# A change to a kernel

A Trainium2 kernel in raw Bass. Each change is traced through the code before it is run; then its result is given, and at the end why.

## The inputs

The reference program's inputs, by name, type and shape:

~~~text
x: float32 [2, 512, 512]
ctx_2048: float32 [2, 1024, 512]
mask_BxS2_bk0: bool [2, 1024]
mask_BxS2_ff1: float32 [2, 1024]
L0_attn_Wq: float32 [512, 512]
L0_attn_Wk: float32 [512, 512]
L0_attn_Wv: float32 [512, 512]
L0_attn_Wo: float32 [512, 512]
L0_ffn_gate_weight: float32 [16, 512]
L0_ffn_e_score_correction_bias: float32 [16]
L0_ffn_gate_proj: float32 [16, 352, 512]
L0_ffn_up_proj: float32 [16, 352, 512]
L0_ffn_down_proj: float32 [16, 512, 352]
L0_ffn_shared_gate_w: float32 [704, 512]
L0_ffn_shared_up_w: float32 [704, 512]
L0_ffn_shared_down_w: float32 [512, 704]
L1_attn_w_in: float32 [3072, 512]
L1_attn_w_out: float32 [512, 2048]
L1_attn_rms_w: float32 [512]
L1_xattn_Wq: float32 [512, 512]
L1_xattn_bq: float32 [512]
L1_xattn_Wk: float32 [512, 512]
L1_xattn_bk: float32 [512]
L1_xattn_Wv: float32 [512, 512]
L1_xattn_bv: float32 [512]
L1_xattn_Wqf: float32 [64, 32]
L1_xattn_Wkf: float32 [64, 32]
L1_xattn_Wo: float32 [512, 512]
L1_xattn_bo: float32 [512]
L1_ffn_w_shared1: float32 [512, 352]
L1_ffn_w_shared2: float32 [352, 512]
L1_ffn_w1: float32 [8, 512, 352]
L1_ffn_w2: float32 [8, 352, 512]
L1_ffn_w_router: float32 [512, 8]
~~~

## The kernel

This version passes the check below. Parts that the changes do not touch are left out, as marked.

~~~python
from contextlib import ExitStack
import concourse.bass as bass
from concourse import mybir
F32 = mybir.dt.float32
F32R = mybir.dt.float32r
BF16 = mybir.dt.bfloat16
I32 = mybir.dt.int32
U8 = mybir.dt.uint8
ALU = mybir.AluOpType
ACT = mybir.ActivationFunctionType
AX = mybir.AxisListType
P = 128
B, T, D = 2, 512, 512
NTOK = B * T
NT = NTOK // P
TT = T // P
KD = D // P
SC = 1024
CT = SC // P
# ... lines 20 to 25 left out
class Signal:
    def __init__(self, sem):
        self.sem, self.value, self.by, self.planned, self.raised = sem, {}, {}, 0, {}
    def plan(self, key, by=1):
        assert key not in self.value, key
        self.planned += by
        self.value[key], self.by[key] = self.planned, by
    def after(self, *key):
        return self.sem, self.value[key]
    def up(self, *key):
        step = 16 if self.by[key] >= 16 else 1
        self.raised[key] = self.raised.get(key, 0) + step
        assert self.raised[key] <= self.by[key], key
        return self.sem, step
class Chain:
    def __init__(self, sem):
        self.sem, self.n = sem, 0
    def up(self):
        self.n += 1
        return self.sem, 1
    def now(self):
        return self.sem, self.n
class Kernel:
    def __init__(self, nc, t, ctx):
        self.nc, self.t, self.ctx = nc, t, ctx
        self.pe, self.act, self.dve, self.pool, self.sp = nc.tensor, nc.scalar, nc.vector, nc.gpsimd, nc.sync
        self.signals = {}
        self.d = Chain(ctx.enter_context(nc.semaphore("dve_chain")))
        self.g = Chain(ctx.enter_context(nc.semaphore("pool_chain")))
        self.bank = [ctx.enter_context(nc.psum_tensor(f"bank{i}", [P, 512], F32)) for i in range(8)]
    def event(self, name, stage=""):
# ... lines 57 to 62 left out
        self.ones, self.earlier = self.sb("ones", [P], BF16), self.sb("earlier", [P], BF16)
# ... lines 64 to 102 left out
    def sb(self, name, shape, dt=F32, scope=None):
        return (scope or self.ctx).enter_context(self.nc.sbuf_tensor(name, [P] + list(shape), dt))
# ... lines 105 to 111 left out
def low_part(dve, lo, src, hi, scale=None, bias=None):
    hi = hi.bitcast(F32)
    if bias is not None:
        return dve.scalar_tensor_tensor(out=lo, in0=src, scalar=bias, in1=hi, op0=ALU.add, op1=ALU.subtract)
    if scale is not None:
        return dve.scalar_tensor_tensor(out=lo, in0=src, scalar=scale, in1=hi, op0=ALU.mult, op1=ALU.subtract)
    return dve.tensor_tensor(lo, src, hi, ALU.subtract)
class Norm:
    def __init__(self, k, name, sb, y=None, rms=None, banks=None):
        self.k, self.name, self.rms, self.banks = k, name, rms, banks or [i % 4 for i in range(NT)]
        n, self.roots = NT, 1 if rms is None else 2
        self.stats, self.moments, self.var = k.stats, sb("moments", [n]), sb("var", [self.roots * n])
        self.inverse, self.u = sb("inv", [self.roots * n]), sb("u", [self.roots * n])
        self.inv = self.inverse[:, (self.roots - 1) * n:]
        self.y = [sb(f"y{i}", [D])[:, :] for i in range(4)] if y is None else y
        self.slots = min(n, len(self.y))
        self.s_y, self.s_t, self.s_hi, self.s_lo = (k.event(f"n_{x}") for x in ("y", "t", "hi", "lo"))
        self.s_shift, self.s_x, self.s_w = k.event("shift", "n"), k.event("moved", "n"), k.event("rms", "n")
        for i in range(n):
            for s in (self.s_y, self.s_t, self.s_hi, self.s_lo):
                s.plan((name, i))
        if rms is not None:
            self.w, self.ln, self.shift = sb("w", [KD]), sb("ln", [n]), sb("shift", [n])
            self.s_shift.plan((name,))
            self.s_x.plan((name,))
            self.s_w.plan((name,), 16)
# ... lines 138 to 285 left out
class Attention:
# ... lines 287 to 293 left out
    def __init__(self, k, name, w_qkv, w_out, heads, qtiles, hd, rotary=None, rms=None):
# ... lines 295 to 298 left out
        sb = lambda nm, shape, dt=F32: k.sb(f"{name}_{nm}", shape, dt, s)
        self.kt, self.vt, self.wt = qtiles, qtiles + 1, qtiles + 2
        self.WH, self.WL = sb("WH", [2 * qtiles + 2, KD, P], F32R), sb("WL", [2 * qtiles + 2, KD, P], F32R)
        self.raw = sb("raw", [2, KD, P])
# ... lines 303 to 312 left out
        self.top, self.total, self.inv = (sb(x, [self.SLOTS, 4]) for x in ("top", "total", "inv"))
# ... lines 314 to 320 left out
        self.queries = [qtiles - 1] + list(range(qtiles - 1))
# ... lines 322 to 370 left out
    def plan(self):
        k, N = self.k, self.name
        sig = lambda x: k.event(x, "a")
# ... lines 374 to 377 left out
        self.s_proj, self.s_vt, self.s_s, self.s_tp, self.s_av, self.s_out = map(sig, (
            "proj", "vt", "s", "tp", "av", "out"))
        self.s_whi, self.s_hi, self.s_vev, self.s_vhi, self.s_ex, self.s_phi, self.s_ohi, self.s_rhi = map(
            sig, ("whi", "hi", "vev", "vhi", "ex", "phi", "ohi", "rhi"))
# ... lines 382 to 401 left out
        freed, ring, self.staged = [[], []], 0, {}
# ... lines 403 to 462 left out
        up, dn = slice(0, hd), slice(hd, P)
# ... lines 464 to 471 left out
        e, N = self.k.sp, self.name
# ... lines 473 to 518 left out
        e, N = self.k.pool, self.name
# ... lines 520 to 557 left out
        e, N = self.k.pool, self.name
# ... lines 559 to 562 left out
        e, N = self.k.act, self.name
# ... lines 564 to 603 left out
        e, N = self.k.act, self.name
# ... lines 605 to 613 left out
        e, N = self.k.act, self.name
# ... lines 615 to 620 left out
        e, N = self.k.act, self.name
# ... lines 622 to 649 left out
        e, N, X = self.k.dve, self.name, self.k.X
# ... lines 651 to 701 left out
        e, N, s = self.k.dve, self.name, self.slot[x]
# ... lines 703 to 709 left out
        e, N, X = self.k.dve, self.name, self.k.X
# ... lines 711 to 739 left out
        e, N = self.k.pe, self.name
# ... lines 741 to 759 left out
        e, N, Q = self.k.pe, self.name, self.qtiles
# ... lines 761 to 799 left out
        e, N = self.k.pe, self.name
# ... lines 801 to 823 left out
        e, N, sl = self.k.pe, self.name, m % self.SLOTS
# ... lines 825 to 839 left out
        e, N = self.k.pe, self.name
# ... lines 841 to 861 left out
class Memory:
    HALF = CT // 2
    def __init__(self, k, ctxT, ctx_rows, mask):
        self.k, self.ctxT, self.rows, self.mask = k, ctxT, ctx_rows, mask
        self.scale = float(D) ** -0.5
        self.scope = s = ExitStack()
        sb = lambda nm, shape, dt=F32: k.sb(f"m_{nm}", shape, dt, s)
        self.craw, self.rraw = k.craw, sb("rraw", [CT, D])
        self.CH, self.CL = sb("CH", [KD, SC], F32R), sb("CL", [KD, SC], F32R)
        self.RH, self.RL = sb("RH", [CT, D], F32R), sb("RL", [CT, D], F32R)
        self.ma, self.mf = sb("ma", [B, SC], U8), sb("mf", [SC])
        self.mb, self.valid, self.ones = sb("mb", [B, SC], BF16), sb("valid", [B]), sb("ones", [P], BF16)
        self.E = [sb(f"E{i}", [SC]) for i in range(2)]
        self.PH, self.PL = [sb(f"PH{i}", [SC], F32R) for i in range(2)], [sb(f"PL{i}", [SC], F32R) for i in range(2)]
        self.top, self.total = sb("top", [NT, 2]), sb("total", [NT, 2])
        self.nb, self.inv = sb("nb", [NT]), sb("inv", [NT])
        self.norm = Norm(k, "m", lambda nm, shape: sb(f"n_{nm}", shape), banks=list(range(NT)))
        sig = lambda x: k.event(x, "m")
        self.s_mask, self.s_c0, self.s_c1, self.s_r = map(sig, ("mask", "c0", "c1", "r"))
        self.s_ones, self.s_mf, self.s_mb, self.s_clo_pool, self.s_rlo_pool = map(
            sig, ("ones", "mf", "mb", "clo_pool", "rlo_pool"))
        self.s_valid, self.s_clo_dve, self.s_rlo_dve = map(sig, ("valid", "clo_dve", "rlo"))
        self.s_chi, self.s_rhi, self.s_phi, self.s_ex = map(sig, ("chi", "rhi", "phi", "ex"))
        self.s_s, self.s_tp, self.s_out = map(sig, ("s", "tp", "out"))
        self.s_nb, self.s_plo, self.s_x = map(sig, ("nb", "plo", "x"))
        self.s_mask.plan((), 32)
        self.s_ones.plan(())
        for b in range(B):
            if b:
                self.s_c0.plan((b,), 16)
                self.s_c1.plan((b,), 16)
            self.s_r.plan((b,), 16)
            for s_ in (self.s_mf, self.s_mb, self.s_valid):
                s_.plan((b,))
            for kk in range(KD):
                self.s_chi.plan((b, kk))
                (self.s_clo_dve if self.on_dve(b, kk) else self.s_clo_pool).plan((b, kk))
            for c in range(CT):
                self.s_rhi.plan((b, c))
                (self.s_rlo_dve if c % 2 else self.s_rlo_pool).plan((b, c))
        for i in range(NT):
            for h in range(2):
                for s_ in (self.s_s, self.s_tp, self.s_phi, self.s_plo):
                    s_.plan((i, h))
                self.s_ex.plan((i, h))
            for s_ in (self.s_out, self.s_nb, self.s_x):
                s_.plan((i,))
    def on_dve(self, b, kk):
        return b == 1 and kk % 2 == 0
    def sp(self, entry):
# ... lines 912 to 916 left out
        for b in range(B):
            if b:
                e.wait_ge(*self.s_clo_pool.after(0, KD - 1))
                e.dma_start(self.craw[:, 0:2, :], self.ctxT[b, :, 0:2, :]).then_inc(*self.s_c0.up(b))
                e.dma_start(self.craw[:, 2:4, :], self.ctxT[b, :, 2:4, :]).then_inc(*self.s_c1.up(b))
            if b:
                e.wait_ge(*self.s_rlo_pool.after(0, CT - 2))
                e.wait_ge(*self.s_rlo_dve.after(0, CT - 1))
            e.dma_start(self.rraw[:, :, :], self.rows[b]).then_inc(*self.s_r.up(b))
# ... lines 926 to 947 left out
    def _context_low(self, e, b, which, event):
        for kk in which:
            e.wait_ge(*self.s_chi.after(b, kk))
            low_part(e, self.CL[:, kk, :], self.craw[:, kk, :], self.CH[:, kk, :]).then_inc(*event.up(b, kk))
    def _rows_low(self, e, b, which, event):
        for c in which:
            e.wait_ge(*self.s_rhi.after(b, c))
            low_part(e, self.RL[:, c, :], self.rraw[:, c, :], self.RH[:, c, :]).then_inc(*event.up(b, c))
    def act(self, entry):
# ... lines 957 to 964 left out
        for n in range(NT + 2):
            if n == TT:
                self._context_high(1)
            if 1 <= n <= NT:
                i = n - 1
                for h in range(2):
# ... lines 971 to 973 left out
                    e.activation(self.PH[i % 2][:, h * 512:h * 512 + 512], self.k.bank[4 + h][:, :], ACT.Copy).then_inc(
# ... lines 975 to 977 left out
            if n < NT:
# ... lines 979 to 981 left out
                for h in range(2):
                    e.activation(self.E[n % 2][:, h * 512:h * 512 + 512], self.k.bank[(2 * n + h) % 4][:, :], ACT.Exp,
                                 bias=self.nb[:, n:n + 1], scale=self.scale,
                                 accum_out=self.total[:, n, h:h + 1]).then_inc(*self.s_ex.up(n, h))
    def _context_high(self, b):
        e = self.k.act
        if b:
            e.wait_ge(*self.s_s.after(b * TT - 1, 1))
        for kk in range(KD):
# ... lines 991 to 994 left out
            e.activation(self.CH[:, kk, :], self.craw[:, kk, :], ACT.Copy).then_inc(*self.s_chi.up(b, kk))
    def _rows_high(self, b):
# ... lines 997 to 1000 left out
        for c in range(CT):
            e.activation(self.RH[:, c, :], self.rraw[:, c, :], ACT.Copy).then_inc(*self.s_rhi.up(b, c))
# ... lines 1003 to 1033 left out
    def _dve_top(self, n):
        e, d, nb = self.k.dve, self.k.d, self.nb[:, n:n + 1]
        for h in range(2):
            e.wait_ge(*self.s_s.after(n, h))
            e.tensor_reduce(self.top[:, n, h:h + 1], self.k.bank[(2 * n + h) % 4][:, :], AX.X, ALU.max).then_inc(*d.up())
        e.wait_ge(*d.now())
        e.tensor_reduce(nb, self.top[:, n, :], AX.X, ALU.max, negate=True).then_inc(*d.up())
        e.wait_ge(*d.now())
        e.tensor_scalar(nb, nb, self.scale, None, ALU.mult).then_inc(*self.s_nb.up(n))
    def _dve_weights(self, i):
        e, d, inv = self.k.dve, self.k.d, self.inv[:, i:i + 1]
        for h in range(2):
            a = slice(h * 512, h * 512 + 512)
            e.wait_ge(*self.s_phi.after(i, h))
            low_part(e, self.PL[i % 2][:, a], self.k.bank[4 + h][:, :], self.PH[i % 2][:, a]).then_inc(*self.s_plo.up(i, h))
# ... lines 1049 to 1088 left out
    def _pe_out(self, i, emptied):
        e, b, bk = self.k.pe, i // TT, 6 + i % 2
        if i % TT == 0:
            e.wait_ge(*self.s_rlo_pool.after(b, CT - 2))
            e.wait_ge(*self.s_rlo_dve.after(b, CT - 1))
# ... lines 1094 to 1096 left out
        product(e, self.k.bank[bk][:, :], [(self.PH[i % 2][:, c * P:(c + 1) * P], self.PL[i % 2][:, c * P:(c + 1) * P])
                                           for c in range(CT)],
                [(self.RH[:, c, :], self.RL[:, c, :]) for c in range(CT)]).then_inc(*self.s_out.up(i))
# ... lines 1100 to 1111 left out
    def _pe_scores(self, i, emptied):
        e, b, ts = self.k.pe, i // TT, slice(i * P, i * P + P)
        if i % TT == 0:
            e.wait_ge(*self.s_clo_pool.after(b, KD - 1))
            if b == 1:
                e.wait_ge(*self.s_clo_dve.after(b, 2))
        for h in range(2):
# ... lines 1119 to 1122 left out
                    [(self.CH[:, kk, a], self.CL[:, kk, a]) for kk in range(KD)], last=False)
            if i % TT == 0 and h == 0:
                e.wait_ge(*self.s_mb.after(b))
# ... lines 1126 to 1138 stand in the diff
        sb = lambda nm, shape, dt=F32: k.sb(f"{name}_{nm}", shape, dt, s)
        self.sb = sb
# ... lines 1141 to 1147 stand in the diff
        spare = [raw[:, a:a + D] for a in range(0, KD * cols - D + 1, D)] + [self.draw[:, c, :] for c in range(3)]
        self.back = [self.rows, spare + [sb(f"back{i}", [D])[:, :] for i in range(len(spare), NT)]]
        xb, ob = sb("xb", [self.XB * D]), sb("ob", [self.OB * D])
        self.xb, self.ob = ([x[:, i * D:(i + 1) * D] for i in range(n)] for x, n in ((xb, self.XB), (ob, self.OB)))
        self.scratch, self.taken = {"early": xb, "late": ob}, {"early": 0, "late": 0}
        self.XH, self.XL = sb("XH", [KD, P], F32R), sb("XL", [KD, P], F32R)
        self.gate = sb("gate", [INNER])
        self.HH, self.HL = sb("HH", [3, P], F32R), sb("HL", [3, P], F32R)
        self.rw, self.RH, self.RL = sb("rw", [KD, R]), sb("rh", [KD, R], F32R), sb("rl", [KD, R], F32R)
        self.bs, self.sc, self.den = sb("bs", [R]), sb("sc", [NT, R]), sb("den", [NT])
        self.chosen = sb("chosen", [NT + 1, R], BF16)
        self.idx = sb("idx", [top, NT], mybir.dt.uint32)
        self.wj = sb("wj", [top, NT])
        self.owner, self.ends = sb("owner", [64], mybir.dt.int32), sb("ends", [R + 2], mybir.dt.int32)
        self.norm = Norm(k, name, lambda nm, shape: sb(f"n_{nm}", shape), self.rows)
        self.steps = [("shared", 0, i) for i in range(NT)] + [("routed", None, i) for i in range(self.NR)] + [
            ("shared", x, i) for x in range(1, shared) for i in range(NT)]
        self.first, self.last = NT, NT + self.NR - 1
        self.groups = 4 if bias is not None else 1
        self.experts = [0] + [shared + g * (R // self.groups) + x for x in range(R // self.groups)
                              for g in range(self.groups)] + list(range(1, shared))
        self.plan()
# ... lines 1170 to 1173 left out
        at = self.taken[where]
# ... lines 1175 to 1188 left out
    def in_turn(self, a):
        return a.rearrange("p t (g s) -> p t s g", g=self.groups)
    def turns(self, a):
        return a.rearrange("p t (s g) -> p t s g", g=self.groups)
    def plan(self):
        k, N = self.k, self.name
        sig = lambda x: k.event(x, "f")
        self.s_router, self.s_bias = sig("router"), sig("bias")
# ... lines 1197 to 1203 stand in the diff
        self.s_got = [[sig(f"got{x}_{i}") for i in range(NT)] for x in range(2)]
        self.s_passed = sig("passed")
        self.s_rlo, self.s_shifted, self.s_chosen, self.s_place, self.s_idx, self.s_owner, self.s_ends = map(
            sig, ("rlo", "shifted", "chosen", "place", "idx", "owner", "ends"))
        self.s_xlo, self.s_hid, self.s_htlo, self.s_ev, self.s_x = map(sig, ("xlo", "hid", "htlo", "ev", "x"))
        self.s_across, self.s_turned = sig("across"), sig("turned")
        self.s_logits, self.s_pos, self.s_xt, self.s_g, self.s_u, self.s_ht, self.s_out = map(
            sig, ("logits", "pos", "xt", "g", "u", "ht", "out"))
        self.s_router.plan((N,), 16)
        if self.bias is not None:
# ... lines 1214 to 1216 left out
        for s_ in (self.s_rhi, self.s_rlo, self.s_logits, self.s_prob, self.s_chosen, self.s_pos, self.s_place,
                   self.s_owner, self.s_ends):
            s_.plan((N,))
# ... lines 1220 to 1232 stand in the diff
        for w in range(self.UB + 1, W + 1):
            self.s_passed.plan((N, w))
            if w == (W - 1 if self.shared > 1 else min(self.R - self.top + 4, W)):
                self.s_passed.plan((N, "early", 0))
            if w == (W - 1 if self.shared > 1 else W):
                self.s_passed.plan((N, "early", 1))
        for j in range(self.top):
# ... lines 1240 to 1258 left out
        self.ahead = 2 if self.shared > 1 else 0
        first = min(2, self.top)
        self.order = [(j, i) for j in range(first) for i in range(NT)] + [
            (j, i) for b in range(B) for j in range(first, self.top) for i in range(b * TT, b * TT + TT)]
        self.adds = [x for x in self.order if x[0] >= self.ahead]
        for j, i in self.adds:
# ... lines 1265 to 1273 stand in the diff
        e.dma_start(self.rw[:, :, :], self.router.rearrange("(k p) n -> p k n", p=P)).then_inc(*self.s_router.up(N))
        if self.bias is not None:
            e.dma_start(self.bs[:, :], self.bias.rearrange("(a n) -> a n", a=1).broadcast_to([P, self.R])).then_inc(
                *self.s_bias.up(N))
        for n in range(self.first - 2, self.last + 3):
            i = n + 2 - self.first
            if i < self.NR:
                if i < self.top:
# ... lines 1282 to 1291 left out
    def sp_landed(self):
        e, N = self.k.sp, self.name
        e.wait_ge(*self.s_ev.after(N, self.last))
        for t in range(self.OB):
            i = self.NR - self.OB + t
            e.wait_ge(*self.s_kept[i % self.OB].after(N, i))
# ... lines 1298 to 1312 stand in the diff
        m.then_inc(*self.s_dlo.up(N, 0))
        self._load_down(1)
        for w in (1, 2):
            self._up(w)
            self._down(w)
        for j in range(self.top):
# ... lines 1319 to 1321 left out
            for i in range(NT):
                e.indirect_dma_start(out=self.k.table[0:self.NR * P, :],
                                     out_offset=bass.IndirectOffsetOnAxis(ap=self.idx[:, j, i:i + 1], axis=0),
                                     in_=self.rows[i], in_offset=None).then_inc(*self.s_sent[j].up(N))
# ... lines 1326 to 1358 left out
    def _gather_early(self, j):
        e, N, W = self.k.pool, self.name, len(self.experts)
        if j:
            e.wait_ge(*self.s_ulo.after(N, W - 1))
            e.wait_ge(*self.s_dlo.after(N, W - 1))
        reg = self.k.pool_registers[4]
        self._load_bounded(e, self.k.pool_loaded[0:1], [reg], self.ends[0:1, self.R + j:self.R + j + 1])
        e.wait_ge(self.s_ev.sem, reg)
        e.sem_inc(*self.s_passed.up(N, "early", j))
# ... lines 1368 to 1371 left out
        for reg, x in zip(to, loaded):
# ... lines 1373 to 1382 left out
    def _gather(self, j, i):
        self.k.pool.indirect_dma_start(
            out=self.back[j % 2][i], out_offset=None, in_=self.k.table[0:self.NR * P, :],
            in_offset=bass.IndirectOffsetOnAxis(ap=self.idx[:, j, i:i + 1], axis=0)).then_inc(
# ... lines 1387 to 1389 left out
    def _load_up(self, w):
        e, N = self.k.pool, self.name
        if w:
            e.wait_ge(*self.s_ulo.after(N, w - 1))
        e.dma_start(self.uraw[:, :, :], self.w_up[self.experts[w]]).then_inc(*self.s_up.up(N, w))
# ... lines 1395 to 1397 left out
    def _load_down(self, w):
        e, N, x = self.k.pool, self.name, self.experts[w]
        if w:
            e.wait_ge(*self.s_dlo.after(N, w - 1))
        e.dma_start(self.draw[:, 0:2, :], self.w_down[x, 0:256, :].rearrange("(k p) n -> p k n", p=P)).then_inc(
            *self.s_down.up(N, w))
        e.dma_start(self.draw[0:96, 2, :], self.w_down[x, 256:INNER, :]).then_inc(*self.s_down.up(N, w))
    def _up(self, w):
        e, N, b = self.k.pool, self.name, self.buffer(w)
        e.wait_ge(*self.s_up.after(N, w))
        e.tensor_copy(self.UH[:, b, :, :], self.uraw[:, :, :]).then_inc(*self.s_uhi.up(N, w))
        e.wait_ge(*self.s_uhi.after(N, w))
        low_part(e, self.UL[:, b, :, :], self.uraw[:, :, :], self.UH[:, b, :, :]).then_inc(*self.s_ulo.up(N, w))
        if w + 1 < len(self.experts):
            self._load_up(w + 1)
    def _down(self, w):
        e, N, b = self.k.pool, self.name, self.down_buffer(w)
# ... lines 1415 to 1417 left out
        m.then_inc(*self.s_dhi.up(N, w))
        e.wait_ge(*self.s_dhi.after(N, w))
        for half in self.halves():
            m = self._down_low(w, half)
        m.then_inc(*self.s_dlo.up(N, w))
        if w + 1 < len(self.experts):
            self._load_down(w + 1)
    def act(self, entry):
        e, N, bank = self.k.act, self.name, self.k.bank
        e.wait_ge(*entry)
        e.wait_ge(*self.s_router.after(N))
        e.activation(self.RH[:, :, :], self.rw[:, :, :], ACT.Copy).then_inc(*self.s_rhi.up(N))
        self.norm.act(then=self._act_first)
        self._act_logits(1)
        if self.bias is not None:
            e.wait_ge(*self.s_logits.after(N))
            e.activation(self.sc[:, :, :], self._logits(), ACT.Sigmoid).then_inc(*self.s_prob.up(N))
        else:
            e.wait_ge(*self.s_shifted.after(N))
            e.activation(self.sc[:, :, :], self.sc[:, :, :], ACT.Exp).then_inc(*self.s_prob.up(N))
# ... lines 1438 to 1452 left out
    def _act_logits(self, b):
        e, N = self.k.act, self.name
        e.wait_ge(*self.s_across.after(N, b))
        e.activation(self.ob[b][0:self.R, :], self.k.bank[4 + b][0:self.R, :], ACT.Copy).then_inc(*self.s_turned.up(N, b))
    def _act_rows(self, i):
        e, N = self.k.act, self.name
        e.wait_ge(*self.s_xt.after(N, i))
        if i >= 1:
            e.wait_ge(*(self.s_u if self.gated else self.s_g).after(N, self.first + i - 1))
# ... lines 1462 to 1471 stand in the diff
            e.wait_ge(*self.s_down.after(N, 0))
            ps, ks = self.halves()[i - KD]
            e.activation(self.DH[ps, db, ks, :], self.draw[ps, ks, :], ACT.Copy).then_inc(*self.s_dhi_act.up(N, i - KD))
# ... lines 1475 to 1479 left out
    def dve(self, entry):
        e, N, X, bank = self.k.dve, self.name, self.k.X, self.k.bank
        e.wait_ge(*entry)
        e.wait_ge(*self.s_rhi.after(N))
        low_part(e, self.RL[:, :, :], self.rw[:, :, :], self.RH[:, :, :]).then_inc(*self.s_rlo.up(N))
        e.memset(self.chosen[:, NT, :], 0.0).then_inc(*self.k.d.up())
        self.norm.dve()
# ... lines 1487 to 1494 stand in the diff
                self._dve_rows(0)
            if n < len(self.steps) and self.gated:
                e.wait_ge(*self.s_gate.after(N, n))
# ... lines 1498 to 1521 left out
    def _some(self, steps, n):
        for _ in range(n):
            next(steps, None)
    def _dve_rows(self, i):
        e, N = self.k.dve, self.name
# ... lines 1527 to 1530 left out
        e, N, X = self.k.dve, self.name, self.k.X
# ... lines 1532 to 1543 left out
        e, N, X = self.k.dve, self.name, self.k.X
# ... lines 1545 to 1552 left out
    def _ranks(self, v, same, before, ge, top):
# ... lines 1554 to 1569 left out
        e.tensor_scalar(before, before, 0.5 - top, None, ALU.is_ge).then_inc(*d.up())
# ... lines 1571 to 1576 left out
    def _largest(self, v, above):
        e, d, R, top = self.k.dve, self.k.d, self.R, self.top
        best, nth, both = self.banked(0, 384, [NT, 8]), self.banked(7, 256, [NT, R]), self.banked(7, 384, [NT, R])
        of, equal = self.scratched("of", "early", [NT]), self.scratched("equal", "early", [NT, R])
        each = lambda a: a.rearrange("p (t a) -> p t a", a=1).broadcast_to([P, NT, R])
        e.wait_ge(*d.now())
        for i in range(NT):
            e.max(out=best[:, i, :], in_=v[:, i, :]).then_inc(*d.up())
            yield
        least = best[:, :, top - 1:top].broadcast_to([P, NT, R])
        e.wait_ge(*d.now())
        e.tensor_tensor(above, v, least, ALU.is_gt).then_inc(*d.up())
        yield
        e.tensor_tensor(equal, v, least, ALU.is_equal).then_inc(*d.up())
        yield
        e.wait_ge(*d.now())
        e.tensor_reduce(of, above, AX.X, ALU.add).then_inc(*d.up())
        yield
        self._sums(nth, equal)
        yield
        e.wait_ge(*d.now())
        e.tensor_tensor(nth, nth, each(of), ALU.add).then_inc(*d.up())
        yield
        e.wait_ge(*d.now())
# ... lines 1601 to 1609 stand in the diff
        late = lambda name, shape: self.scratched(name, "late", shape)
# ... lines 1611 to 1617 stand in the diff
        e.memset(self.go[:, :, 0:1], 0.0).then_inc(*d.up())
        yield
        kept = self.taken["early"]
        if self.bias is not None:
            G, TOPG, factor = self.groups, 2, 2.5
            S_ = R // G
            bs, cb, gb = self.banked(0, 144, [R]), self.banked(0, 160, [NT, R]), self.banked(0, 288, [NT, G])
            ch, pair, gs = early("ch", [NT, R]), early("pair", [NT * G, 6]), early("gs", [NT, G])
            gt, before = early("gt", [NT * G, S_]), self.banked(0, 320, [NT, G])
            ge = [early(f"ge{i}", [NT, G]) for i in range(2)]
# ... lines 1628 to 1634 stand in the diff
                                ALU.add).then_inc(*d.up())
                yield
            flat = lambda a: a.rearrange("p t (g s) -> p (t g) s", g=G)
# ... lines 1638 to 1647 left out
            group = yield from self._ranks(gs, gb, before, ge, TOPG)
            gf = group.rearrange("p t g -> p (t g)")
            e.wait_ge(*d.now())
# ... lines 1651 to 1657 stand in the diff
            e.wait_ge(*self.s_logits.after(N))
            e.tensor_reduce(mx, lg, AX.X, ALU.max).then_inc(*d.up())
            yield
            e.wait_ge(*d.now())
            e.tensor_tensor(sc, lg, each(mx), ALU.subtract).then_inc(*self.s_shifted.up(N))
            yield
            e.wait_ge(*self.s_prob.after(N))
            rest = self.banked(0, 144, [NT])
            e.tensor_reduce(rest, sc, AX.X, ALU.add).then_inc(*d.up())
            yield
            e.wait_ge(*d.now())
            e.reciprocal(rest, rest).then_inc(*d.up())
            yield
# ... lines 1671 to 1683 stand in the diff
        self._sums(nth, mine)
        yield
        order = late("order", [NT, R])
        e.wait_ge(*d.now())
        e.tensor_tensor(order, nth, mine, ALU.mult).then_inc(*d.up())
        yield
        more, tiles, below = early("more", [R, 7]), self.banked(0, 480, [R]), early("below", [R, R])
        end, before, place = late("end", [R]), early("before", [R]), late("place", [NT, R])
# ... lines 1692 to 1733 left out
        e.tensor_tensor(self.turns(share), self.in_turn(sc), self.turns(mine), ALU.mult).then_inc(*d.up())
# ... lines 1735 to 1761 left out
    def _tables(self, end, ones, count):
        e, d, N, R, NR = self.k.dve, self.k.d, self.name, self.R, self.NR
        past = ones[:, :, :].rearrange("p n r -> p (n r)").bitcast(BF16).rearrange("p (n r) -> p n r", r=R)
        e.tensor_scalar(self.ends[0:1, 0:R], end[0:1, :], float(self.s_out.value[N, NT - 1]), None, ALU.add).then_inc(
# ... lines 1766 to 1785 left out
    def pe(self, entry):
        e, N, bank = self.k.pe, self.name, self.k.bank
# ... lines 1788 to 1792 left out
        emptied.update({4 + b: self.s_turned.after(N, b) for b in range(B)})
        emptied[7] = self.s_place.after(N)
        at = {}
        for n in range(len(self.steps) + 1):
            if n == self.first:
                self._pe_down(n - 1, at, emptied)
# ... lines 1799 to 1805 stand in the diff
            if n >= 1 and n != self.first:
                self._pe_down(n - 1, at, emptied)
            if n < len(self.steps):
                e.wait_ge(*(self.s_hid if self.gated else self.s_gate).after(N, n))
                e.wait_ge(*emptied[1])
                for c, (r0, rows) in enumerate(ITILES):
                    m = e.transpose(bank[1][0:rows, c * P:(c + 1) * P], self.gate[:, r0:r0 + rows], self.k.ident[:, :])
# ... lines 1813 to 1815 left out
        e, N = self.k.pe, self.name
# ... lines 1817 to 1824 left out
        e, N, R = self.k.pe, self.name, self.R
# ... lines 1826 to 1833 left out
    def _pe_turn_logits(self, b):
        e, N, R = self.k.pe, self.name, self.R
# ... lines 1836 to 1839 left out
        if b == B - 1:
            m.then_inc(*self.s_logits.up(N))
    def _pe_places(self, emptied):
        e, N, R = self.k.pe, self.name, self.R
# ... lines 1844 to 1846 left out
        e.wait_ge(*self.s_chosen.after(N))
# ... lines 1848 to 1851 left out
        e.matmul(out, self.k.ones[:, :], self.chosen[:, NT:, :].broadcast_to([P, NT + 1, R]), start=False, stop=True).then_inc(*self.s_pos.up(N))
        emptied[0] = self.s_place.after(N)
    def _weights_at(self, n, at):
        e, N = self.k.pe, self.name
        kind, x, i = self.steps[n]
        if kind == "shared":
            w = 0 if x == 0 else len(self.experts) - 1
            if i == 0:
                e.wait_ge(*self.s_ulo.after(N, w))
# ... lines 1861 to 1865 left out
        if i % 8 == 0:
            m = min(8, self.NR - i)
            self._load_bounded(e, self.k.pe_loaded[0:m], self.k.pe_registers[i // 8 % 2][0:m], self.owner[0:1, i:i + m])
# ... lines 1869 to 1875 stand in the diff
        self._weights_at(n, at)
        buf = at[n][1]
        if kind == "shared":
# ... lines 1879 to 1891 left out
    def _pe_down(self, n, at, emptied):
        e, N, bk = self.k.pe, self.name, self.out_bank(n)
        kind, x, i = self.steps[n]
        reg, _, buf = at[n]
        if reg is None:
            if i == 0:
                e.wait_ge(*self.s_dlo.after(N, 0 if x == 0 else len(self.experts) - 1))
        else:
            e.wait_ge(self.s_dlo.sem, reg)
# ... lines 1901 to 1904 left out
        product(e, self.k.bank[bk][:, :], [(self.HH[0:rows, c, :], self.HL[0:rows, c, :])
                                           for c, (_, rows) in enumerate(ITILES)],
                [(flat(self.DH[0:rows, buf, c, :]), flat(self.DL[0:rows, buf, c, :]))
                 for c, (_, rows) in enumerate(ITILES)]).then_inc(*self.s_out.up(N, n))
# ... lines 1909 to 1914 left out
class Linear:
    HN, HD, FD = 16, 32, 64
    G, VA, NP = P // 32, 33, 8
    PAIRS = {5: (0, 1, 2), 6: (3, 4, 5), 7: (6, 7)}
    def __init__(self, k, t, free):
        self.k, self.t, self.free = k, t, free
        HN, HD, FD, VA, NP = self.HN, self.HD, self.FD, self.VA, self.NP
        self.scope = s = ExitStack()
        sb = lambda nm, shape, dt=F32: k.sb(f"lin_{nm}", shape, dt, s)
# ... lines 1924 to 1930 left out
        self.raw = sb("raw", [KD, D])
# ... lines 1932 to 1952 left out
        sig = lambda x: k.event(x, "l")
        self.s_w, self.s_small, self.s_fr, self.s_ctx, self.s_am, self.s_bo = map(
            sig, ("w", "small", "fr", "ctx", "am", "bo"))
        self.s_frz, self.s_zero, self.s_flo, self.s_wlo_pool, self.s_clo_pool = map(
            sig, ("frz", "zero", "flo", "wlo", "clo_pool"))
# ... lines 1958 to 1960 left out
        self.s_wlo_dve, self.s_clo_dve, self.s_klo, self.s_v, self.s_kf, self.s_vlo, self.s_kflo = map(
            sig, ("wlo_dve", "clo_dve", "lo", "v", "kf", "vlo", "kflo"))
# ... lines 1963 to 1965 left out
        self.s_q, self.s_qf, self.s_read, self.s_ot, self.s_out = map(sig, ("g", "u", "s", "ot", "out"))
# ... lines 1967 to 2017 left out
    def weights(self, x, kk, a):
# ... lines 2019 to 2030 left out
    def sp(self, entry):
# ... lines 2032 to 2046 left out
        for b in range(B):
            for h in range(2):
# ... lines 2049 to 2052 left out
                if h == 0:
                    if b:
                        e.wait_ge(*self.s_kf.after(b - 1, CT - 1, 1))
# ... lines 2056 to 2068 left out
    def pool(self, entry):
# ... lines 2070 to 2079 left out
        for x in "kq":
            e.wait_ge(*self.s_fhi.after(x))
            low_part(e, self.F[x][1][:, :], self.FR[x][:, :], self.F[x][0][:, :]).then_inc(*self.s_flo.up(x))
# ... lines 2083 to 2092 left out
    def _weights_low(self, e, x, event):
        for kk in range(KD):
            if self.on_pool(x, kk) == (event is self.s_wlo_pool):
                e.wait_ge(*self.s_whi.after(x, kk))
                hi, lo = self.weights(x, kk, slice(0, D))
                low_part(e, lo, self.raws(x)[:, kk, :], hi).then_inc(*event.up(x, kk))
    def _context_low(self, e, b, h, which, event):
        hs = slice(h * 512, h * 512 + 512)
        for kk in which:
            e.wait_ge(*self.s_chi.after(b, h, kk))
            low_part(e, self.CL[:, kk, hs], self.craw[kk], self.CH[:, kk, hs]).then_inc(*event.up(b, h, kk))
    def act(self, entry):
        e, bank = self.k.act, self.k.bank
# ... lines 2106 to 2110 left out
        for b in range(B):
            if b:
                self._context_high(b, 0, range(KD))
            for i in range(CT):
# ... lines 2115 to 2119 left out
                if i % 4 == 0:
                    for c in range(KD):
                        e.wait_ge(*self.s_k.after(b, i // 4, c))
                        e.activation(self.KH[:, c, :], bank[c][:, :], ACT.Identity, bias=self.bk[:, c:c + 1]).then_inc(
# ... lines 2124 to 2170 left out
        for kk in which:
# ... lines 2172 to 2182 left out
        for kk in which:
            e.activation(self.CH[:, kk, h * 512:h * 512 + 512], self.craw[kk], ACT.Copy).then_inc(
                *self.s_chi.up(b, h, kk))
    def dve(self, entry):
        e, d, bank, X = self.k.dve, self.k.d, self.k.bank, self.k.X
        HD, VA = self.HD, self.VA
# ... lines 2189 to 2194 left out
        for b in range(B):
# ... lines 2196 to 2198 left out
            for i in range(CT):
# ... lines 2200 to 2207 left out
                if i % 4 == 0:
                    for c in range(KD):
                        e.wait_ge(*self.s_khi.after(b, i // 4, c))
                        low_part(e, self.KL[:, c, :], bank[c][:, :], self.KH[:, c, :], bias=self.bk[:, c:c + 1]).then_inc(
# ... lines 2212 to 2224 left out
        for b in range(B):
            for c in range(KD + 1):
                if c < KD:
                    e.wait_ge(*self.s_qhi.after(b, c))
                    low_part(e, self.KL[:, c, :], bank[c % 2][:, :], self.KH[:, c, :], bias=self.bq[:, c:c + 1]).then_inc(
# ... lines 2230 to 2253 left out
    def _sums_low(self):
        e, FD, VA = self.k.dve, self.FD, self.VA
        for h in range(2):
            ps, es = slice(h * FD, (h + 1) * FD), slice(h * VA, (h + 1) * VA)
            e.wait_ge(*self.s_kvhi.after(h))
            low_part(e, self.kvL[ps, :, es], self.acc[ps, :, es], self.kvH[ps, :, es]).then_inc(*self.s_kvlo.up(h))
    def _values_and_features(self, b, i):
        e, bank = self.k.dve, self.k.bank
        before = (b, i - 1) if i else (b - 1, CT - 1)
# ... lines 2263 to 2274 left out
        low_part(e, self.vHL[i % 2][:, 1, :, :], self.v[:, :, :], self.vHL[i % 2][:, 0, :, :]).then_inc(
            *self.s_vlo.up(b, i))
        for c in range(2):
            fs = slice(c * 512, c * 512 + 512)
            e.wait_ge(*self.s_kfhi.after(b, i, c))
            low_part(e, self.kfL[i % 2][:, fs], self.kf[:, fs], self.kfH[i % 2][:, fs]).then_inc(
# ... lines 2281 to 2297 left out
        e, bank = self.k.pe, self.k.bank
# ... lines 2299 to 2329 left out
    def _pe_keys(self, b, h, emptied):
# ... lines 2331 to 2335 left out
        for c in range(KD):
            if c in emptied:
                e.wait_ge(*emptied[c])
            for kk in range(KD):
                if b == 0 and h == 0 and c == 0:
                    e.wait_ge(*self.s_clo_dve.after(0, 0, kk))
# ... lines 2342 to 2345 left out
    def _pe_values_and_features(self, b, i, emptied):
        e, bank = self.k.pe, self.k.bank
# ... lines 2348 to 2352 left out
        product(e, bank[4][:, :], [(self.CH[:, kk, a], self.CL[:, kk, a]) for kk in range(KD)],
                [self.weights("v", kk, slice(0, D)) for kk in range(KD)]).then_inc(*self.s_vp.up(b, i))
# ... lines 2355 to 2368 left out
    def _pe_contract(self, b, i, emptied):
        e, bank, VA = self.k.pe, self.k.bank, self.VA
        e.wait_ge(*self.s_vlo.after(b, i))
        e.wait_ge(*self.s_kflo.after(b, i, 1))
        for r, ps in self.PAIRS.items():
# ... lines 2374 to 2378 left out
            for d, p in enumerate(ps):
                fs, at = slice(p * P, p * P + P), d * 4 * VA
                both = self.vHL[i % 2][:, :, 2 * p:2 * p + 2, :].rearrange("p x h e -> p x (h e)")
# ... lines 2382 to 2390 left out
    def _pe_query(self, b, c, emptied):
        e, r = self.k.pe, c % 2
        e.wait_ge(*emptied[r])
        product(e, self.k.bank[r][:, :], [self.weights("q", kk, slice(c * P, c * P + P)) for kk in range(KD)],
                [(self.k.YH[:, kk, b * T:b * T + T], self.k.YL[:, kk, b * T:b * T + T])
                 for kk in range(KD)]).then_inc(*self.s_q.up(b, c))
# ... lines 2397 to 2430 left out
    def _pe_project(self, b, i, emptied):
# ... lines 2432 to 2434 left out
            e.wait_ge(*self.s_wlo_pool.after("o", KD - 1))
        e.wait_ge(*self.s_olo.after(b, i))
        e.wait_ge(*emptied[r])
# ... lines 2438 to 2443 stand in the diff
def program(nc, t):
    with ExitStack() as ctx:
        k = Kernel(nc, t, ctx)
# ... lines 2447 to 2457 left out
        rows = lambda x: x.rearrange("b (t p) d -> p (b t) d", p=P)
        for i, s in enumerate(s_in):
            k.sp.dma_start(k.X[:, 2 * i:2 * i + 2, :], rows(t["x"])[:, 2 * i:2 * i + 2, :]).then_inc(*s.up())
# ... lines 2461 to 2470 left out
        k.context_ahead(t["ctxT"])
        entry = None
        stages = (
# ... lines 2474 to 2485 stand in the diff
            stage.pool(entry)
            stage.act(entry)
            if entry is None:
                stage.dve(entry, loaded)
            else:
                stage.dve(entry)
            stage.pe(entry)
# ... lines 2493 to 2496 left out
        for i in range(NT):
            k.sp.wait_ge(*stage.done(i))
            k.sp.dma_start(rows(t["out"])[:, i:i + 1, :], k.X[:, i:i + 1, :]).then_inc(*s_end.up())
# ... lines 2500 to 2516 left out
    q, kk, v, o = (i[f"L0_attn_W{x}"].T for x in "qkvo")
# ... lines 2518 to 2521 left out
    kk, v = w[:, 2048:2560], w[:, 2560:]
# ... lines 2523 to 2532 left out
    up = np.stack(two(i["L0_ffn_shared_up_w"]) + list(i["L0_ffn_up_proj"]))
# ... lines 2534 to 2564 left out
~~~

## The check

Each version is built for the chip and then run in the instruction-level simulator with its race detector on. The run must end, and the outputs must be finite and agree with the reference within bounds. A version can fail by a data race, a semaphore race, a deadlock, NaN or inf, wrong values, a read of memory that it has not written, or a refusal by the build. The simulator fills memory that was never written with NaN and refuses most reads of bytes that still belong to an earlier tile. The race detector takes semaphore waits and drains, with what follows from them, as order. Queue order serves between TensorE's matmuls and transposes, except in the row-tile case below; on another engine it does not order a compute instruction's write after an earlier compute instruction's read, whatever the distance. It also counts as data races, when nothing orders them, two engines on one PSUM bank and 32-partition quadrant, reads included; two matmuls from different row tiles of one tiling mode into one bank and quadrant; and two Pool instructions in which different Q7 cores both read or both write the same 16 partitions, the cores being counted from each operand's start partition. A wait on an engine's compute instruction covers its earlier compute instructions. Most reads of SBUF or PSUM bytes last written under another tensor's name are refused, padding included.

## Change 1, to the kernel above

~~~diff
--- before.py
+++ after.py
@@ -1126,13 +1126,17 @@
             e.matmul(self.k.bank[bk][:, :], self.ones[:, :], self.mb[:, b, a], start=False, stop=True).then_inc(
                 *self.s_s.up(i, h))
             emptied[bk] = self.s_ex.after(i, h)
+    def freed(self):
+        raw = [self.s_clo_pool.after(B - 1, KD - 1), self.s_clo_dve.after(B - 1, KD - 2)]
+        rows = [self.s_rlo_pool.after(B - 1, CT - 2), self.s_rlo_dve.after(B - 1, CT - 1)]
+        return {"raw": raw, "draw": rows, "weights": [self.s_s.after(NT - 1, 1)]}
     def end(self):
         self.scope.close()
         return self.s_x.after(NT - 1)
 class Mixture:
     XB, OB, UB, DB = 3, 2, 3, 3
-    def __init__(self, k, name, w_up, w_down, routed, shared, gated, router, bias, top):
-        self.k, self.name, self.w_up, self.w_down = k, name, w_up, w_down
+    def __init__(self, k, name, w_up, w_down, routed, shared, gated, router, bias, top, freed, turn, apart=0):
+        self.k, self.name, self.w_up, self.w_down, self.freed, self.turn = k, name, w_up, w_down, freed, turn
         self.R, self.shared, self.gated, self.router, self.bias, self.top = routed, shared, gated, router, bias, top
         self.NR = (top * NTOK + routed * (P - 1)) // P
         self.scope = s = ExitStack()
@@ -1141,7 +1145,10 @@
         R, cols = routed, INNER * (2 if gated else 1)
         self.cols = cols
         self.uraw, self.draw = sb("uraw", [KD, cols]), sb("draw", [3, D])
-        self.UH, self.UL = sb("UH", [self.UB, KD, cols], F32R), sb("UL", [self.UB, KD, cols], F32R)
+        self.UH = sb("UH", [self.UB, KD, cols], F32R)
+        if apart:
+            sb("apart", [apart])
+        self.UL = sb("UL", [self.UB, KD, cols], F32R)
         self.DH, self.DL = sb("DH", [self.DB, 3, D], F32R), sb("DL", [self.DB, 3, D], F32R)
         self.rows = [sb(f"row{i}", [D])[:, :] for i in range(NT)]
         raw = self.uraw[:, :, :].rearrange("p k n -> p (k n)")
@@ -1197,7 +1204,7 @@
         self.s_up, self.s_down = sig("up"), sig("down")
         self.s_xin = [sig(f"x_in{i}") for i in range(self.XB)]
         self.s_kept = [sig(f"kept{i}") for i in range(self.OB)]
-        self.s_uhi_act, self.s_dhi_act, self.s_rhi, self.s_prob = map(sig, ("uhi_act", "dhi_act", "rhi", "prob"))
+        self.s_dhi_act, self.s_rhi, self.s_prob = map(sig, ("dhi_act", "rhi", "prob"))
         self.s_xhi, self.s_gate, self.s_hthi = map(sig, ("xhi", "gate", "hthi"))
         self.s_uhi, self.s_ulo, self.s_dhi, self.s_dlo = map(sig, ("uhi", "ulo", "dhi", "dlo"))
         self.s_sent = [sig(f"sent{j}") for j in range(6)]
@@ -1220,13 +1227,11 @@
         for b in range(B):
             self.s_across.plan((N, b))
             self.s_turned.plan((N, b))
-        for kk in range(KD):
-            self.s_uhi_act.plan((N, kk))
         for i in range(2):
             self.s_dhi_act.plan((N, i))
         for w in range(len(self.experts)):
             self.s_up.plan((N, w), 16)
-            for s_ in (self.s_ulo, self.s_dlo) + ((self.s_uhi, self.s_dhi) if w else ()):
+            for s_ in (self.s_ulo, self.s_dlo, self.s_uhi) + ((self.s_dhi,) if w else ()):
                 s_.plan((N, w))
             self.s_down.plan((N, w), 32)
         W = len(self.experts)
@@ -1265,9 +1270,9 @@
             self.s_x.plan((N, j, i))
         self.added = {}
     def buffer(self, w):
-        return (self.s_ulo.value[self.name, w]) % self.UB
+        return (self.s_ulo.value[self.name, w] + self.turn) % self.UB
     def down_buffer(self, w):
-        return (self.s_dlo.value[self.name, w]) % self.DB
+        return (self.s_dlo.value[self.name, w] + self.turn) % self.DB
     def sp(self, entry):
         e, N = self.k.sp, self.name
         e.wait_ge(*entry)
@@ -1298,15 +1303,17 @@
             e.sem_inc(*self.s_ev.up(N, "landed", t))
     def pool(self, entry):
         e, N, W = self.k.pool, self.name, len(self.experts)
+        for x in self.freed["raw"]:
+            e.wait_ge(*x)
+        self._load_up(0)
+        for x in self.freed["draw"]:
+            e.wait_ge(*x)
+        self._load_down(0)
+        for x in self.freed["weights"]:
+            e.wait_ge(*x)
+        self._up(0)
         e.wait_ge(*entry)
-        self._load_up(0)
-        self._load_down(0)
         e.wait_ge(*self.norm.s_y.after(N, NT - 1))
-        for kk in range(KD):
-            e.wait_ge(*self.s_uhi_act.after(N, kk))
-            m = low_part(e, self.UL[:, self.buffer(0), kk, :], self.uraw[:, kk, :], self.UH[:, self.buffer(0), kk, :])
-        m.then_inc(*self.s_ulo.up(N, 0))
-        self._load_up(1)
         for i, half in enumerate(self.halves()):
             e.wait_ge(*self.s_dhi_act.after(N, i))
             m = self._down_low(0, half)
@@ -1462,10 +1469,7 @@
         e.activation(self.XH[:, :, :], self.k.bank[0][:, :].rearrange("p (c t) -> p c t", c=KD), ACT.Copy).then_inc(
             *self.s_xhi.up(N, i))
     def _act_first(self, i):
-        e, N, b, db = self.k.act, self.name, self.buffer(0), self.down_buffer(0)
-        if i < KD:
-            e.wait_ge(*self.s_up.after(N, 0))
-            e.activation(self.UH[:, b, i, :], self.uraw[:, i, :], ACT.Copy).then_inc(*self.s_uhi_act.up(N, i))
+        e, N, db = self.k.act, self.name, self.down_buffer(0)
         if i == TT:
             self._act_logits(0)
         if KD <= i < KD + 2:
@@ -1487,8 +1491,7 @@
         routing = self._route()
         adds, done = self.adds, 0
         self.x_last = {}
-        if self.bias is None:
-            self._some(routing, 4)
+        self._some(routing, 4 if self.bias is None else 10)
         for n in range(len(self.steps) + 1):
             if n == self.first:
                 self._evict(n - 1)
@@ -1601,9 +1604,7 @@
         e.scalar_tensor_tensor(out=both, in0=nth, scalar=float(top), in1=equal, op0=ALU.is_le,
                                op1=ALU.mult).then_inc(*d.up())
         yield
-        e.wait_ge(*d.now())
-        e.tensor_tensor(above, above, both, ALU.add).then_inc(*d.up())
-        yield
+        return both
     def _route(self):
         e, d, N, R = self.k.dve, self.k.d, self.name, self.R
         early = lambda name, shape: self.scratched(name, "early", shape)
@@ -1611,7 +1612,7 @@
         den, sc, lg = self.den[:, :], self.sc[:, :, :], self._logits()
         each = lambda a: a.rearrange("p (t a) -> p t a", a=1).broadcast_to([P, NT, R])
         self.go, chosen = self.banked(7, P, [NT, R]), early("chosen", [NT, R])
-        e.wait_ge(*self.s_logits.after(N))
+        e.wait_ge(*(self.s_logits if self.bias is None else self.s_prob).after(N))
         e.memset(self.go, 1.0).then_inc(*d.up())
         yield
         e.wait_ge(*d.now())
@@ -1628,7 +1629,6 @@
             e.wait_ge(*self.s_bias.after(N))
             e.tensor_copy(bs, self.bs[:, :]).then_inc(*d.up())
             yield
-            e.wait_ge(*self.s_prob.after(N))
             e.wait_ge(*d.now())
             for to in (cb, ch):
                 e.tensor_tensor(to, sc, bs.rearrange("p (a r) -> p a r", a=1).broadcast_to([P, NT, R]),
@@ -1651,7 +1651,7 @@
             e.tensor_tensor(gt, c4, gf.rearrange("p (n a) -> p n a", a=1).broadcast_to([P, NT * G, S_]),
                             ALU.mult).then_inc(*d.up())
             yield
-            yield from self._largest(gt.rearrange("p (t g) s -> p t (g s)", g=G), chosen)
+            level = yield from self._largest(gt.rearrange("p (t g) s -> p t (g s)", g=G), chosen)
         else:
             factor = 1.0
             mx = early("mx", [NT])
@@ -1671,13 +1671,14 @@
             e.wait_ge(*d.now())
             e.tensor_tensor(sc, sc, each(rest), ALU.mult).then_inc(*d.up())
             yield
-            yield from self._largest(sc, chosen)
-        C, self.taken["early"] = chosen, kept
+            level = yield from self._largest(sc, chosen)
+        self.taken["early"] = kept
         mine, share = late("mine", [NT, R]), late("share", [NT, R])
         e.wait_ge(*d.now())
-        e.tensor_copy(self.turns(self.chosen[:, 0:NT, :]), self.in_turn(C)).then_inc(*self.s_chosen.up(N))
-        yield
-        e.tensor_copy(self.turns(mine), self.in_turn(C)).then_inc(*d.up())
+        e.tensor_tensor(self.turns(self.chosen[:, 0:NT, :]), self.in_turn(chosen), self.in_turn(level),
+                        ALU.add).then_inc(*self.s_chosen.up(N))
+        yield
+        e.tensor_tensor(self.turns(mine), self.in_turn(chosen), self.in_turn(level), ALU.add).then_inc(*d.up())
         yield
         e.wait_ge(*d.now())
         nth = self.banked(7, 256, [NT, R])
@@ -1799,7 +1800,7 @@
                 self._pe_rows(0, emptied)
             if n < len(self.steps):
                 self._pe_up(n, at, emptied)
-            if n == 3:
+            if n == 2:
                 self._pe_places(emptied)
             if self.first <= n < self.last:
                 self._pe_rows(n + 1 - self.first, emptied)
@@ -1869,7 +1870,7 @@
         reg = self.k.pe_registers[i // 8 % 2][i % 8]
         v = e.snap(reg, min_val=1, max_val=64)
         e.wait_ge(self.s_ulo.sem, reg)
-        at[n] = (reg, bass.ds(v % self.UB, 1), bass.ds(v % self.DB, 1))
+        at[n] = (reg, bass.ds((v + self.turn) % self.UB, 1), bass.ds((v + self.turn) % self.DB, 1))
     def _pe_up(self, n, at, emptied):
         e, N, bank = self.k.pe, self.name, self.k.bank
         kind, x, i = self.steps[n]
@@ -2438,6 +2439,9 @@
         product(e, self.k.bank[r][:, :], [(self.oH[i % 2][:, c, :], self.oL[i % 2][:, c, :]) for c in range(KD)],
                 [self.weights("o", c, slice(0, D)) for c in range(KD)]).then_inc(*self.s_out.up(b, i))
         emptied[r] = self.s_x.after(b, i)
+    def freed(self):
+        queries = [self.s_q.after(B - 1, KD - 1)]
+        return {"raw": queries, "draw": [], "weights": []}
     def end(self):
         self.scope.close()
         return self.s_x.after(B - 1, TT - 1)
@@ -2474,12 +2478,12 @@
                 lambda: Attention(k, "a0", t["a0_qkv"], t["a0_wo"], heads=4, qtiles=1, hd=32),
                 lambda: Memory(k, t["ctxT"], t["ctx"], t["mem_mask"]),
                 lambda: Mixture(k, "f0", t["f0_up"], t["f0_down"], routed=16, shared=2, gated=True,
-                                router=t["f0_router"], bias=t["f0_bias"], top=6),
+                                router=t["f0_router"], bias=t["f0_bias"], top=6, freed=stage.freed(), turn=2),
                 lambda: Attention(k, "a1", t["a1_qkv"], t["a1_wo"], heads=2, qtiles=4, hd=64, rotary=t["rotary"],
                                   rms=t["rms_w"]),
                 lambda: Linear(k, t, stage.projections_done()),
                 lambda: Mixture(k, "f1", t["f1_up"], t["f1_down"], routed=8, shared=1, gated=False,
-                                router=t["f1_router"], bias=None, top=2))
+                                router=t["f1_router"], bias=None, top=2, freed=stage.freed(), turn=1, apart=256))
         for make in stages:
             stage = make()
             stage.sp(entry)
~~~

### Trace

1. Hunks in order.
 - `Memory.freed` is new: wait lists over clo, rlo and s_s.
 - `Mixture.__init__` takes `freed`, `turn` and `apart`. An unused tile `apart` may sit between UH and UL.
 - `uhi_act` is dropped, and `s_uhi` is planned for w=0 too.
 - `buffer` and `down_buffer` add `turn`.
 - `pool` does load_up(0), load_down(0) and `_up(0)` before `entry`. The Act-fed low loop and the separate `_load_up(1)` go.
 - `_act_first` loses the UH copy.
 - DVE runs 10 routing steps ahead when bias is present.
 - `_largest` returns `both` (bank 7, 384..) instead of adding it into `above`.
 - `_route` waits on `s_prob` first in the bias case, and two adds replace two copies.
 - `_pe_places` moves from n=3 to n=2.
 - The PE register slots get `turn`.
 - `Linear.freed` is new, and the constructor calls change: f0 turn=2, f1 turn=1 with apart=256.

2. Signal counts. `_up(0)` raises `s_uhi.up(N, 0)` and `s_ulo.up(N, 0)` once each. Both are planned at 1. Its tail calls `_load_up(1)`, which waits for `s_ulo.after(N, 0)`, so uraw is rewritten only after both Pool reads. The old explicit `_load_up(1)` is gone, so `s_up` for w=1 is still raised by one DMA. No printed reader of `s_uhi_act` remains. In `_act_first` the name `b` had its only printed use in the removed lines, and `db` stays. Closed.

3. Slots. f0 has 1+16+1 = 18 experts. For w=0 in f0, ulo is 1 if the event starts there, and (1+2)%3 = 0. For w=1 and 2 the slots are 1 and 2. In f1 ulo begins at 19, and (19+1)%3 = 2, followed by 0 and 1. PE uses `(v + self.turn) % self.UB`, the same formula. dlo is planned once per expert beside ulo, so one v serves both buffers. Reuse distance stays three experts, and a constant turn does not alter the `passed` guards. Closed.

4. f0 early writes, in bytes per partition. uraw is 4·704·4 = 11264, draw is 6144, and UH is 33792. With offsets from the scope base: uraw 0..11264, draw 11264..17408, UH slot 0 17408..28672, UL slot 0 51200..62464. Memory has rraw, CH, CL, RH and RL at 16384 each. Question: does UL slot 0 meet RH, which `_pe_out(7)` reads after the last score? The answer depends on craw (16384).
 - With craw at the same base: rraw 16384..32768, CH ..49152, CL ..65536, RH from 65536. UL slot 0 then lies in CL only.
 - With craw elsewhere, rraw starts at 0 and RH at 49152, which would overlap.
 The allocation of `k.craw` is left out. The key names fit the first layout: "raw" waits for readers of craw, "draw" for readers of rraw, "weights" for readers of CL.

5. Under that layout, are all accessors covered? For craw, Pool clo(1,3) waits for chi(1,3), and `s_clo_dve.after(1, 2)` covers DVE kk 0 and 2. Act's reads of craw come before chi, and a wait covers earlier instructions. For rraw, pool c=6 and DVE c=7 are the last, each behind its rhi. Draw crosses from craw into rraw at 16384, and it is issued after both lists. UH slot 0 is in rraw, so it is covered. UL slot 0 is in CL, whose last reader is the score product of (7,1), ahead of the ones matmul that raises `s_s`. The Trainium skill's TensorE page says matmuls complete in program order, so `s_s.after(7, 1)` covers it. Pool's own earlier reads and writes are also behind these semaphore waits, which answers the GPSIMD page's warning about consecutive Pool instructions. `_load_up(1)` touches only uraw again. DH, rows and UH slots 1 and 2 are written after `entry`.

6. f1 early writes. cols 352: uraw 0..5632, draw 5632..11776, UH 11776..28672, apart 1024, UL from 29696. Slot 2: UH 23040..28672, UL 40960..46592. The UL slot starts exactly at 5·8192, and a Linear tile of [KD, D] is 8192 bytes. Without the gap it would start at 39936 and touch the block below. The tiles made before `raw` in Linear are in left-out lines, so it cannot be shown which block holds the o weights or a late feature tile. `s_q.after(1, 3)` marks the end of query products, after all context, key and value products on PE. The gap and the turn point to one specific block being avoided. Open, with no printed conflict.

7. Does the early Pool wait deadlock? Pool blocks on PE's last score or last query product. The previous stage's Pool code is already queued ahead, so no work of that stage stands behind this wait. `stage.freed()` is evaluated inside `make()` while `stage` is still the previous object. Closed.

8. PSUM in the ten early routing steps. DVE memsets `self.go` in bank 7 and writes bs and cb in bank 0. The sigmoid on Act reads `_logits()`. Could both touch one bank? `self.s_prob.after(N)` now precedes the first memset, so the sigmoid is over. Norm's transposes of bank 0 come before logits on PE, and both evictions precede it: Act's by queue position before sigmoid with s_prob raised later, DVE's own by data. s_prob needs only s_logits, which PE produces before its step loop by the visible order of Act and PE. No cycle there. In f1 the Exp reads SBUF `sc`, so waiting only on s_logits stays clean.

9. The merged add. `both` is f32 in bank 7 at 384..512, and `chosen` is in SBUF. The PSUM page allows one PSUM tensor input per Vector instruction, and each add has one. `e.wait_ge(*d.now())` stands ahead of the first add and covers `both` and `above`. The second add only reads the same inputs. `nth` at 256..384 is disjoint from `both` for NT·R = 128. Reset of `taken` goes to `kept`, taken after `chosen` was allocated, so `chosen` is not overlaid. Values are 0 or 1, exact in bf16. Is `above` used as complete elsewhere? Its only printed consumers are these adds.

10. `_pe_places` at n=2. PE waits for `s_chosen` after `_pe_up(2)` and before `_pe_down(1)`. DVE must therefore issue the chosen add before it evicts step 1. f1: yields are 2+2+3, then `_largest` 8+6 = 14, then chosen, 22 in all; 4 run early, leaving 18. f0: 5 printed, a hidden group part, gt, 14 and chosen; 10 run early and one add was saved. The number of steps per iteration, and whether they stand before the eviction, are left out. The early 10 and the saved yield are in the direction that this move needs. A cycle here would be a deadlock, and the printed code does not show one.

11. PE's places write to bank 0 after s_chosen. DVE's bank 0 uses (`best`, cb) all come earlier, and the wait covers them. The adds after it read SBUF and bank 7. Closed.

12. Space: f0 grows by nothing, and f1 by 1 KiB on tiles half as wide as f0's. No sum is needed.

13. Weighing. No certain fault appears. Possible ones, in the order met: f0 routing count at n=2 (deadlock), then f1's early write over a Linear tile still read (race). The riskiest new access is f0's UL slot 0, closed by `"weights": [self.s_s.after(NT - 1, 1)]` under the layout that the lists imply. The forecast is a pass, with the hidden layout and counts as the remaining risk.

Verdict before the run: it passes the check (chance of passing: 71 in 100).

### Result

The version passed the check. It also gave the right result on a Trainium2 chip.

## Why change 1 passed

A near version failed with a data race:

~~~text
PsumBankConflict: PSUM bank conflict (core 0): Activation READ(bank7) and the earlier DVE WRITE(bank7) both use PSUM bank 7, partitions 0-31, and nothing orders them: the earlier instruction is DVE instruction #703 and engine Activation is only synchronized with DVE instructions through #702.
Prior Instruction I-6667 : DVE Memset wait:S[f_logits]>=1 out=[dt.float32@bank7_set+128:[[512, 128], [1, 128]]] mode=Const constant=1065353216  update:S[dve_chain]++1
Current Instruction I-5860 : ACT Activation wait:S[f_logits]>=1 out=[dt.float32@f0_sc_set:[[128, 128], [1, 128]]] in=[dt.float32@bank7_set:[[512, 128], [1, 128]], 0, 1, 0] func=ActivationFunctionType.Sigmoid  update:S[f_prob]++1
~~~

From that version to this one:

~~~diff
--- before.py
+++ after.py
@@ -1613,5 +1613,5 @@
         each = lambda a: a.rearrange("p (t a) -> p t a", a=1).broadcast_to([P, NT, R])
         self.go, chosen = self.banked(7, P, [NT, R]), early("chosen", [NT, R])
-        e.wait_ge(*self.s_logits.after(N))
+        e.wait_ge(*(self.s_logits if self.bias is None else self.s_prob).after(N))
         e.memset(self.go, 1.0).then_inc(*d.up())
         yield
@@ -1630,5 +1630,4 @@
             e.tensor_copy(bs, self.bs[:, :]).then_inc(*d.up())
             yield
-            e.wait_ge(*self.s_prob.after(N))
             e.wait_ge(*d.now())
             for to in (cb, ch):
~~~

The easiest break was the early routing of f0. `self._some(routing, 4 if self.bias is None else 10)` now issues the memset of `self.go` in bank 7 before the step loop. The Sigmoid reads `_logits()`, which the message places in bank 7 columns 0 to 127; `self.go` starts at column 128. The columns are disjoint but the bank and partitions are shared. The PSUM page and the checker both forbid unordered use by two engines.

The near version waited there on `self.s_logits`, which also releases the Sigmoid, so memset and Sigmoid could run together. The message names exactly that pair, both with `wait:S[f_logits]>=1`. Its `s_prob` wait stood only after the `self.go` memsets and the copy into `bs`. The passing version waits on `s_prob`, which the Sigmoid raises, before the first memset, so dropping the later wait loses nothing. Without bias, Exp works on `self.sc` in SBUF and `s_logits` suffices.

The kernel before the change also waited only on `s_logits`, but ran no early steps for f0. Its memset came inside the step loop, likely behind the wait on `self.s_gate`, which Act would raise after the Sigmoid; those lines are partly left out.

The trace in hindsight. The forecast was right. Step 8 decided it: `s_prob` precedes the first memset, so the Sigmoid has finished. Step 13 ranked UL slot 0 as riskiest, a separate matter that the near version's failure does not bear on. Step 9 is false in "Its only printed consumers are these adds": `e.tensor_reduce(of, above, AX.X, ALU.add)` in `_largest` also reads `above`; it needs only the strictly greater entries, so leaving `both` out of `above` does not harm it. Step 11 is false in "DVE's bank 0 uses (`best`, cb) all come earlier": `tiles` is `self.banked(0, 480, [R])`, set up after the chosen add, and its use is in left-out lines. Steps 4 and 5 rested on the unseen place of `k.craw`, step 6 on unseen Linear tiles and PE order, step 8 partly on unseen norm evictions, step 10 on unseen loop counts. The pass settles in the simulator the deadlock doubt of step 10 and the overlap doubts of steps 4 and 6. The byte sums, slots and the 22 routing yields recount correctly.

To carry over. When vector work on a PSUM bank is hoisted ahead of a loop, check that its first write waits on the other engine's completed read of that bank, even at disjoint columns, and not on the event that releases both.
